# A change to a kernel

A Trainium2 kernel in raw Bass. Each change is traced through the code before it is run; then its result is given, and at the end why.

## The inputs

From the reference program:

~~~python
kernel_name = 'mk_seq_preln_d2_jaxref_r8_88e21c'
~~~

The reference program's inputs, by name, type and shape:

~~~text
L0_attn_x: float32 [16, 256, 128]
L0_attn_W1: float32 [128, 128]
L0_attn_b1: float32 [128]
L0_attn_W2: float32 [128, 16]
L0_attn_b2: float32 [16]
L0_attn_W3: float32 [128, 16]
L0_attn_b3: float32 [16]
L0_attn_A: float32 [128, 16]
L0_ffn_Wr: float32 [128, 9]
L0_ffn_Wg: float32 [9, 128, 352]
L0_ffn_Wu: float32 [9, 128, 352]
L0_ffn_Wd: float32 [9, 352, 128]
L1_attn_Wk: float32 [128, 128]
L1_attn_Wq: float32 [128, 128]
L1_attn_Wv: float32 [128, 128]
L1_attn_Wu: float32 [128, 128]
L1_attn_kln_w: float32 [8]
L1_attn_kln_b: float32 [8]
L1_attn_qln_w: float32 [8]
L1_attn_qln_b: float32 [8]
L1_ffn_centroids: float32 [64, 128]
L1_ffn_expert_biases: float32 [64]
L1_ffn_Ws_up: float32 [128, 64]
L1_ffn_Ws_down: float32 [64, 128]
L1_ffn_W_up: float32 [64, 128, 64]
L1_ffn_W_down: float32 [64, 64, 128]
~~~

## The kernel

This version passes the check below. Parts that the changes do not touch are left out, as marked.

~~~python
from contextlib import ExitStack
import concourse.bass as bass
from concourse import mybir
F32 = mybir.dt.float32
F32R = mybir.dt.float32r
BF16 = mybir.dt.bfloat16
I32 = mybir.dt.int32
ALU = mybir.AluOpType
ACT = mybir.ActivationFunctionType
AX = mybir.AxisListType
ds = bass.ds
P = 128
LN_EPS = 1e-5
BIG = 1.0e30
def apart(eng, passed):
    eng.sem_inc(passed, 1)
class Tickets:
    def __init__(self, eng, sem, base=0):
        self.eng, self.sem, self.base, self.n = eng, sem, base, 0
    def done(self, ins):
        ins.then_inc(self.sem, 1)
        self.n += 1
        return self.n
    def need(self, ticket):
        self.eng.wait_ge(self.sem, self.base + ticket)
    def link(self, ins):
        self.need(self.done(ins))
def bass_two_layers(nc, x, W1, b1, W2, b2, W3, b3, Wr, Wg, Wu, Wd, WkT, WqT, WvT, WuT, kln_w, kln_b, qln_w, qln_b,
                    cent, ebias, Ws_up, Ws_down, W_up, W_down, out):
    B, L, D = x.shape
    T = B * L
    NT = T // P
    N = W2.shape[1]
    M1 = D + 2 * N
    E1, _, I1 = Wg.shape
    JC = -(-I1 // P)
    IP = JC * P
    K1 = 2
    SUB = 4
# ... lines 40 to 48 left out
    with ExitStack() as ctx:
        def sb(name, shape, dt):
            return ctx.enter_context(nc.sbuf_tensor(name, shape, dt))
        def sem(name):
            return ctx.enter_context(nc.semaphore(name))
        ps = ctx.enter_context(nc.psum_tensor("ps", [P, 8, 512], F32))
        bank = [ps[:, i, :] for i in range(8)]
        x_res = sb("x_res", [P, NT, D], F32)
        ident = sb("ident", [P, P], F32)
        eps_c = sb("eps_c", [P, 1], F32)
        RT = 2 * SUB
        NR = NT // RT
# ... lines 61 to 65 left out
        gpi = sb("gpi", [P, NT * K1], I32)
        gps = sb("gps", [P, 2, 2 * K1], I32)
        yg = sb("yg", [P, 4, K1, D], F32)
        first = ExitStack()
        def sb1(name, shape, dt):
            return first.enter_context(nc.sbuf_tensor(name, shape, dt))
# ... lines 72 to 87 left out
        zrow = sb1("zrow", [P, P], F32)
# ... lines 89 to 106 left out
        base = sb1("base", [P, E1], F32)
# ... lines 108 to 139 left out
        E2, F2 = cent.shape[1], W_up.shape[2]
        K2 = 8
        NP2 = E2 * F2 // P
        WC = 512
# ... lines 144 to 157 stand in the diff
        H = 16
        S = D // H
# ... lines 160 to 196 stand in the diff
        nmh = sb2("nmh", [P, 2, H], F32R)
        pt = sb2("pt", [P, 2, 3, 4, P], F32)
        ot = sb2("ot", [P, 2, 4, 2 * P], F32)
        rc = sb2("rc", [P, 2, H], F32)
# ... lines 201 to 211 stand in the diff
        mr = sb("mr", [P, SUB, E2], F32)
        g4 = sb("g4", [P, 6, SUB, E2], F32)
# ... lines 214 to 219 stand in the diff
        hh4 = sb("hh4", [P, 3, TT], F32R)
        hl4 = sb("hl4", [P, 3, TT], F32R)
        oT4 = sb("oT4", [P, TT], F32)
        y4 = sb("y4", [P, 2, SUB, D], F32)
        NU = NP2 + 1
# ... lines 225 to 229 left out
        pool_own, dve_own, act_own = sem("pool_own"), sem("dve_own"), sem("act_own")
        dve_passed, pool_passed = sem("dve_passed"), sem("pool_passed")
# ... lines 232 to 236 left out
        scat = [sem("scat0"), sem("scat1")]
        tails = sem("tails")
        tails_in = sem("tails_in")
# ... lines 240 to 246 left out
        gps_r = sem("batch_rows")
# ... lines 248 to 259 left out
        c_in, c_const, c_w = sem("c_in"), sem("c_const"), sem("c_w")
        act_c, dve_c1, dve_cf = sem("act_c"), sem("dve_c1"), sem("dve_cf")
        xo_r = sem("rows_copied")
        c_mv, c_rs, c_xn, c_xT, c_xh, c_xl, c_z, c_zs, c_cen, c_sq, c_vs, c_rq, c_n, c_wb, c_nh, c_lo, c_dup, c_vp = (
# ... lines 264 to 266 left out
        c_T, c_qT, c_kT, c_S1, c_mx, c_nm, c_T2, c_q2, c_S2, c_P, c_PV, c_OT, c_F1, c_F2, c_F3, c_F4, c_F5, c_F6 = (
# ... lines 268 to 271 left out
        QU = E1 * I1 // (NPIECE // 2 - 1)
        QC = E1 * JC // (NPIECE // 2 - 1)
        stv = std[:, :].rearrange("p (e j d) -> p e j d", e=E1, j=JC)
        stc = std[:, :].rearrange("p (c d) -> p c d", d=D)
        wdf = wd2[:, :, :, :].rearrange("p c h d -> p (c h d)")
        ACT_1, ACT_2, DVE_1, DVE_2 = 5, 1, 22, 28
        SCATTERED = 16 * RT * K1
# ... lines 279 to 284 stand in the diff
        pool_h, u_sg0 = sem("pool_h"), sem("e_silu_shared")
        def rounds(turn):
            for k in range(NR + 1):
                turn(k, k < NR, k > 0)
        def z_of(s):
            return ps[:, 2 + 2 * s:4 + 2 * s, 0:2 * M1].rearrange("p b (a m) -> p b a m", a=2)
# ... lines 291 to 307 left out
                eng.wait_ge(u_hl, t * (NU - NU // 2) + u // 2 + 1)
        def rows(h, n):
            return slice((h % 4) * HW, (h % 4) * HW + n)
        def wait_q2(eng, b, c):
# ... lines 312 to 317 stand in the diff
            return w[:, c, :, :].rearrange("p h s -> p (h s)").unsqueeze(1).broadcast_to([P, 2, D])
        def turns(turn, eng):
            for i in range(-3, B):
                turn(i, i // 2, i % 2, 0 <= i < B, 1 <= i <= B, -1 <= i < B - 1, -2 <= i < B - 2, -3 <= i < B - 3, i < B - 4)
        block = ctx.enter_context(nc.Block())
        @block.sync
        def _(sp_):
            for i in range(4):
                n = NT // 4
                sp_.dma_start(x_res[:, i * n:(i + 1) * n, :], x_tok[:, i * n:(i + 1) * n, :]).then_inc(x_in[i], 16)
            for o, src in ((0, W1), (D, W2), (D + N, W3)):
                sp_.dma_start(w123[:, o:o + src.shape[1]], src).then_inc(small_in, 16)
            for r in range(2):
                for o, src in ((0, b1), (D, b2), (D + N, b3)):
                    n = src.shape[0]
                    sp_.dma_start(bias[:, r, o:o + n],
                                  src.rearrange("(a n) -> a n", a=1).broadcast_to([P, n])).then_inc(small_in, 16)
            sp_.dma_start(wr_s[:, :], Wr).then_inc(small_in, 16)
            for dst, src, arrived in ((stg, Wg, wg_in), (stu, Wu, wu_in)):
                sp_.dma_start(dst[:, :].rearrange("p (e i) -> p e i", e=E1), src.rearrange("e d i -> d e i")).then_inc(arrived, 16)
            for j in range(JC - 1):
                sp_.dma_start(stv[:, :, j, :], Wd[:, j * P:(j + 1) * P, :].rearrange("e p d -> p e d")).then_inc(wd_in, 16)
            sp_.dma_start(stv[0:R1, :, JC - 1, :],
                          Wd[:, (JC - 1) * P:I1, :].rearrange("e p d -> p e d")).then_inc(wd_in, 16)
            def load_block(b, u):
                src = sp_.value_load(blk_src[0:1, ds(b, 1)], min_val=0, max_val=(E1 - 1) * REG + T)
                sp_.dma_start(xb[:, u, :], xs[ds(src, P), :]).then_inc(xb_in[u], 16)
            for u in range(4):
                sp_.sem_inc(ys_out[u], 16)
            def store_block(b, u):
                sp_.wait_ge(yb_r, b + 1)
                sp_.dma_start(ys[ds(b * P, P), :], yb[:, u, :]).then_inc(ys_out[u], 16)
            sp_.wait_ge(tails, 1)
            for e in range(E1):
                first_row = sp_.value_load(tail[0:1, e:e + 1], min_val=0, max_val=(E1 - 1) * REG + T)
                sp_.dma_start(xs[ds(first_row, P), :], zrow[:, :]).then_inc(tails_in, 16)
            sp_.wait_ge(list_ready, 1)
            for s in range(2):
                sp_.wait_ge(scat[s], SCATTERED * (NR // 2))
# ... lines 357 to 362 stand in the diff
                if b >= 2:
                    store_block(b - 2, b - 2)
            with sp_.Fori(1, NBLK // 4 - 1) as it:
                for u in range(4):
                    b = it * 4 + u
                    sp_.wait_ge(xT_r, b + 1)
                    load_block(b + 4, u)
                    store_block(b - 2, (u - 2) % 4)
            for b in range(NBLK - 6, NBLK):
# ... lines 372 to 382 stand in the diff
            sp_.dma_start(ebi[:, :], ebias.rearrange("(a n) -> a n", a=1).broadcast_to([P, E2])).then_inc(sh_in, 16)
            PC = WC // D
            for c in range(NC):
                if c >= 2:
                    sp_.wait_ge(wd_done, c - 1)
                for q in range(PC):
                    pair = (c % (NC // 2)) * PC + q
                    dst = wst[:, c % 2, q * D:(q + 1) * D]
# ... lines 391 to 393 left out
                    else:
                        sp_.dma_start(dst, W_down[2 * pair:2 * pair + 2].rearrange("two f d -> (two f) d")).then_inc(w_in[c % 2], 16)
            for p in range(2):
                sp_.sem_inc(o_out[p], 16)
            for t in range(T // TT):
                sp_.wait_ge(u_y, t + 1)
                sp_.dma_start(out_tok[:, t * SUB:(t + 1) * SUB, :], y4[:, t % 2, :, :]).then_inc(o_out[t % 2], 16)
            for p in range(2):
                sp_.wait_ge(o_out[p], 16 * ((T // TT) // 2 + 1))
        @block.gpsimd
        def _(pool):
# ... lines 405 to 417 left out
            own.done(pool.affine_select(out=ident[:, :], in_=ident[:, :], compare_op=ALU.not_equal, fill=1.0,
                                        base=0, pattern=[[-1, P]], channel_multiplier=1))
            own.done(pool.affine_select(out=trif[:, :], in_=trif[:, :], compare_op=ALU.is_gt, fill=0.0,
                                        base=0, pattern=[[1, P]], channel_multiplier=-1))
# ... lines 422 to 425 left out
            def scatter_round(r):
# ... lines 427 to 429 left out
                for j in range(RT):
                    for c in range(K1):
                        pool.indirect_dma_start(
                            out=xs, out_offset=bass.IndirectOffsetOnAxis(ap=posi[:, r % 2, j, c:c + 1], axis=0),
                            in_=xo[:, r % 2, j, :], in_offset=None).then_inc(scat[r % 2], 16)
            for r in range(NR):
                scatter_round(r)
# ... lines 437 to 449 stand in the diff
                    for c in range(K1):
                        pool.indirect_dma_start(
                            out=yg[:, 2 * p + u, c, :], out_offset=None, in_=ys,
                            in_offset=bass.IndirectOffsetOnAxis(ap=gps[:, p, u * K1 + c:u * K1 + c + 1], axis=0),
# ... lines 454 to 477 stand in the diff
                                       op=ALU.mult).then_inc(c_n, 1)
                    pool.wait_ge(c_n, b * 2 + n)
                    pool.tensor_tensor(nq[:, 1, :, cols], nq[:, 0, :, cols], over_both(lnw, c), op=ALU.mult).then_inc(pool_w, 1)
                    pool.wait_ge(pool_w, b * 2 + n)
                    pool.tensor_tensor(nq[:, 0, :, cols], nq[:, 1, :, cols], over_both(lnb, c), op=ALU.add).then_inc(c_wb, 1)
            def p1_low(b, p):
                if not isinstance(b, int) or b >= 2:
# ... lines 485 to 491 stand in the diff
                                       dst[:, p, :, :, 0:S].bitcast(F32), op=ALU.subtract).then_inc(c_lo, 1)
            def p2_pool(b, p):
                if not isinstance(b, int) or b >= 2:
                    pool.wait_ge(c_PV, (b - 1) * 4)
                    apart(pool, pool_passed)
                pool.tensor_copy(vp[:, p, :, :, 0:S],
                                 zs[:, p, :, 2 * D:3 * D].rearrange("p u (h s) -> p u h s", h=H)).then_inc(c_vp, 1)
            def parts(c, p, loads):
                pool.wait_ge(w_in[p], loads)
                apart(pool, pool_passed)
                pool.tensor_copy(wh[:, ds(c * WC, WC)], wst[:, p, :]).then_inc(pool_h, 1)
                pool.wait_ge(pool_h, c + 1)
                apart(pool, pool_passed)
                pool.tensor_tensor(wl[:, ds(c * WC, WC)], wst[:, p, :], wh[:, ds(c * WC, WC)].bitcast(F32),
                                   op=ALU.subtract).then_inc(wd_done, 1)
            def shared_parts():
                pool.wait_ge(sh_in, 16 * 4)
                for rows_, cols in ((slice(0, P), slice(0, F2)), (slice(0, F2), slice(F2, F2 + D))):
                    pool.tensor_copy(shh[rows_, cols], shf[rows_, cols]).then_inc(sh_done, 1)
                pool.wait_ge(sh_done, 2)
                for rows_, cols in ((slice(0, P), slice(0, F2)), (slice(0, F2), slice(F2, F2 + D))):
                    pool.tensor_tensor(shl[rows_, cols], shf[rows_, cols], shh[rows_, cols].bitcast(F32),
                                       op=ALU.subtract).then_inc(sh_done, 1)
            def expert_rows():
                pool.tensor_tensor(id64[:, :], ident[:, 0:E2], ident[:, E2:2 * E2], op=ALU.add).then_inc(d_const, 1)
# ... lines 517 to 519 left out
                apart(pool, pool_passed)
                pool.tensor_copy(selr[:, :, :], id64[:, :].unsqueeze(2).broadcast_to([P, E2, F2])).then_inc(d_const, 1)
            def pool_turn(i, half, p, E, F, M, P1, G, A):
                if isinstance(i, int) and i == -3:
# ... lines 524 to 532 stand in the diff
                    parts(i, p, (half + 1) * (16 * WC // D))
                if P1:
                    p1_pool(i + 2, p)
                    p1_low(i + 2, p)
# ... lines 537 to 541 left out
            def pool_tile(t, p, before, N, S):
                for u in range(1, NU, 2):
                    pool.wait_ge(u_hh, t * NU + u + 1)
                    apart(pool, pool_passed)
                    pool.tensor_tensor(hl4[:, u % 3, :], h4[:, u % 3, :], hh4[:, u % 3, :].bitcast(F32),
                                       op=ALU.subtract).then_inc(u_hlp, 1)
            tiles_of(pool, pool_tile)
        @block.scalar
        def _(act):
# ... lines 551 to 558 left out
            def copy_T(dst, first_bank, ready, made, n, s):
                act.wait_ge(made, 2 * n + s + 1)
                act.activation(dst[:, s, :, :].rearrange("p k d -> p (k d)"), bank[first_bank + s][:, :],
                               ACT.Copy).then_inc(ready, 1)
            def w_high(k, arrived, n, src, hi):
                act.wait_ge(arrived, 16 * n)
                act.activation(hi, src, ACT.Copy).then_inc(w_hi, 1)
            def act_round(k, one, two):
                own1, own2 = Tickets(act, act_own, k * ACT_1), Tickets(act, act_own2, (k - 1) * ACT_2)
                r = k - 1
                cols, chunks = slice(r * QU, r * QU + QU), slice(r * QC, r * QC + QC)
# ... lines 570 to 589 left out
                if two:
# ... lines 591 to 594 left out
                    for s in range(2):
                        act.activation(xo[:, r % 2, s * SUB:(s + 1) * SUB, :], xm[:, s, :, :], ACT.Copy).then_inc(xo_r, 1)
# ... lines 597 to 602 left out
            def x_hi(b, v):
                act.wait_ge(xT_r, b + 1)
                act.activation(xbh[:, v, :], bank[0][:, 0:D], ACT.Copy).then_inc(xh_r, 1)
# ... lines 606 to 608 left out
            def h_hi(b, v):
                act.wait_ge(hT_r, b + 1)
                act.activation(hh[:, v, :], bank[2 + v][:, 0:IP], ACT.Copy).then_inc(hh_r, 1)
# ... lines 612 to 625 left out
                    x_hi(b + 1, (b + 1) % 2)
                if b < NBLK:
                    silu(b, b % 2)
                h_hi(b - 1, (b - 1) % 2)
# ... lines 630 to 637 stand in the diff
                act.wait_ge(act_d, n + 1)
                act.activation(rstd[:, p, :], lnv[:, p, :], ACT.Exp, scale=-0.5).then_inc(d_rs, 1)
            def x4_T(n, p):
                act.wait_ge(d_T, n + 1)
                act.activation(xnT4[:, :, :].rearrange("p k t -> p (k t)"), x4_bank(n)[:, :], ACT.Copy).then_inc(d_Tc, 1)
# ... lines 643 to 645 left out
            def x4_weights(n, p):
                act.wait_ge(d_cT, n + 1)
                act.activation(cwT[:, p, :], x4_bank(n)[:, :], ACT.Copy).then_inc(d_cw, 1)
            def act_turn(i, half, p, E, F, M, P1, G, A):
                if i == -3:
                    act.preload_act_table_set(TABLE)
                b1, b2 = i + 1, i + 2
                def exp(g):
                    if E:
# ... lines 655 to 657 left out
                        act.activation(pt[:, g % 2, 0:2, :, :].rearrange("p b j k -> p (b j k)"),
                                       ps[:, 0:2, :].rearrange("p b k -> p (b k)"), ACT.Exp).then_inc(c_P, 1)
                        act.activation(pt[:, g % 2, 2, :, :].rearrange("p j k -> p (j k)"), bank[2], ACT.Exp).then_inc(c_P, 1)
                def out_copy(g):
                    if E:
                        act.wait_ge(c_PV, i * 4 + g + 1)
                        act.activation(ot[:, p, g, :], bank[6][:, 0:2 * P], ACT.Copy).then_inc(c_OT, 1)
                def q2_copy(b, c):
                    act.wait_ge(c_T2, 2 * b + c + 1)
                    act.activation(q2T[:, 2 * c:2 * c + 2, :].rearrange("p g t -> p (g t)"), bank[7], ACT.Copy).then_inc(
                        c_q2 if c else c_q2d, 1)
                def z_copy(u):
                    if P1:
# ... lines 671 to 677 stand in the diff
                    if P1:
                        act.wait_ge(c_zs, 2 * b2 + u + 1)
                        act.activation(csq[:, u, :], zs[:, p, u, 0:2 * D], ACT.Square).then_inc(c_sq, 1)
                if M:
                    act.wait_ge(c_T3, b1 + 1)
                    act.activation(kz[rows(0, KR), 1 - p, :, 0, :], two_banks(3, rows(0, KR)), ACT.Copy)
                if P1:
                    act.wait_ge(c_xT, b2 + 1)
                    act.activation(xch[:, :, :], bank[7][:, 0:2 * P].rearrange("p (u t) -> p u t", u=2),
                                   ACT.Copy).then_inc(c_xh, 1)
                if M:
# ... lines 689 to 691 left out
                    act.wait_ge(c_T, b1 + 1)
                    act.activation(qT[:, :, :], two_banks(5, rows(0, P)), ACT.Copy).then_inc(c_qT, 1)
# ... lines 694 to 712 left out
                if P1:
                    act.wait_ge(c_vs, b2 + 1)
                    act.activation(rql[:, :, :], vsm[:, :, :], ACT.Ln, bias=eps_c[:, 0:1], scale=1.0 / S).then_inc(act_c2, 1)
                    act.wait_ge(act_c2, b2 + 1)
                    act.activation(rq[:, :, :], rql[:, :, :], ACT.Exp, scale=-0.5).then_inc(c_rq, 1)
                exp(2)
                if i == B - 1:
# ... lines 720 to 727 stand in the diff
                    act.wait_ge(c_F3, i)
                    act.activation(ooT[:, :, :], bank[7][:, 0:2 * P].rearrange("p (u t) -> p u t", u=2),
                                   ACT.Copy).then_inc(c_F4, 1)
                exp(3)
                if M:
                    q2_copy(b1, 0)
# ... lines 734 to 748 left out
            def e_hi(t, u):
# ... lines 750 to 752 left out
                else:
                    act.wait_ge(u_h, t * NP2 + u)
# ... lines 755 to 758 left out
                act.activation(hh4[r, u % 3, :], h4[r, u % 3, :], ACT.Copy).then_inc(u_hh, 1)
# ... lines 760 to 788 left out
        def _(dve):
# ... lines 790 to 818 left out
            def dve_round(k, one, two):
# ... lines 820 to 891 left out
                cols, chunks = slice((r - 1) * QU, r * QU), slice((r - 1) * QC, r * QC)
# ... lines 893 to 951 left out
                made = times_x(0)
# ... lines 953 to 961 left out
                made = times_x(1)
# ... lines 963 to 1024 left out
            def y_out(b, u, again):
# ... lines 1026 to 1028 left out
                dve.tensor_reduce(yb[:, u, :], bank[1][:, 0:2 * D].rearrange("p (h d) -> p d h", h=2),
                                  axis=AX.X, op=ALU.add).then_inc(yb_r, 1)
# ... lines 1031 to 1053 left out
            def add_rows(b, p, loads):
                for u in range(2):
                    dve.wait_ge(yg_in[2 * p + u], loads)
                for c in range(K1):
                    for u in range(2):
                        t = ds(2 * b + u, 1)
                        if c == 1:
                            dve.wait_ge(x2_half, 2 * b + u + 1)
                        dve.scalar_tensor_tensor(x_res[:, t, :], yg[:, 2 * p + u, c:c + 1, :], wgt[:, t, c],
                                                 x_res[:, t, :], ALU.mult, ALU.add).then_inc(x2_half if c == 0 else x2_r, 1)
# ... lines 1064 to 1078 stand in the diff
                ins = dve.tensor_scalar(dst[:, c, :, :], ln8[:, j, :].unsqueeze(1).broadcast_to([P, H, S]),
                                        scale if c == 0 else 1.0, None, ALU.mult)
                if j % 2:
                    ins.then_inc(c_w, 1)
            def x4_stats(n, p):
                own = Tickets(dve, dve_s, n * DVE_S)
# ... lines 1085 to 1088 left out
            def routing(n, p):
# ... lines 1090 to 1096 left out
                def high():
                    dve.wait_ge(d_Tc, n + 1)
                    apart(dve, dve_passed)
                    own.done(dve.tensor_copy(xh4[:, p, :], flat(xnT4[:, :, :])))
                def low():
                    own.need(1)
                    dve.tensor_tensor(xl4[:, p, :], flat(xnT4[:, :, :]), xh4[:, p, :].bitcast(F32),
                                      op=ALU.subtract).then_inc(d_hl, 1)
                def affinity():
                    dve.wait_ge(d_af, n + 1)
                    dve.tensor_copy(af[:, :, :], x4_bank(n)[:, 0:SUB * E2].rearrange("p (k e) -> p k e", e=E2)).then_inc(d_afc, 1)
# ... lines 1108 to 1133 left out
                def weights():
# ... lines 1135 to 1137 left out
                    dve.tensor_tensor(cs[:, :, E2:2 * E2], g4[:, 5, :, :], cwh[:, :, :].bitcast(F32),
                                      op=ALU.subtract).then_inc(d_cs, 1)
                    assert own.n == DVE_D, own.n
                return [norm, high, low, affinity, biased, largest, replaced, chosen, sigmoid,
                        then(lambda: dve.reciprocal(g4[:, 3, :, :], g4[:, 2, :, :])),
                        then(lambda: dve.tensor_tensor(g4[:, 4, :, :], g4[:, 3, :, :], g4[:, 1, :, :], op=ALU.mult)),
                        then(lambda: dve.tensor_reduce(s4[:, 0, :], g4[:, 4, :, :], axis=AX.X, op=ALU.add)),
                        then(lambda: dve.tensor_scalar(s4[:, 1, :], s4[:, 0, :], 1e-8, None, ALU.add)),
                        then(lambda: dve.reciprocal(s4[:, 2, :], s4[:, 1, :])),
                        then(lambda: dve.tensor_tensor(g4[:, 5, :, :], g4[:, 4, :, :],
# ... lines 1148 to 1153 stand in the diff
                    if F:
                        dve.wait_ge(c_F1, 2 * i - 1 + u)
                        o = bank[7][:, :].rearrange("p (h w) -> p h w", w=HW)
                        dve.reciprocal(rc[:, u, :], o[:, :, S]).then_inc(dve_cf, 1)
                        dve.wait_ge(dve_cf, 2 * i - 1 + u)
                        dve.tensor_tensor(oo[:, u, :].rearrange("p (h s) -> p h s", h=H), o[:, :, 0:S],
                                          rc[:, u, :].unsqueeze(2).broadcast_to([P, H, S]), op=ALU.mult).then_inc(c_F2, 1)
# ... lines 1161 to 1168 stand in the diff
                    hs = slice(8 * c, 8 * c + 8)
                    dve.wait_ge(c_mx, b1 * 4 + 2 * c + 2)
                    dve.tensor_scalar(nmh[:, :, hs], nm[:, :, hs], 0.0, None, ALU.add).then_inc(dve_nm, 1)
                    dve.wait_ge(dve_nm, b1 * 2 + c + 1)
                    dve.tensor_copy(qs[:, 1 - p, :, hs, KS], nmh[:, :, hs].bitcast(F32))
                    dve.tensor_tensor(qs[:, 1 - p, :, hs, KS + 1], nm[:, :, hs], nmh[:, :, hs].bitcast(F32),
                                      op=ALU.subtract).then_inc(c_nm, 1)
# ... lines 1176 to 1187 stand in the diff
                                      xch[:, :, :].bitcast(F32), op=ALU.subtract).then_inc(c_xl, 1)
                if M:
                    for j in range(KA + 1, 4):
                        ins = dve.tensor_copy(kz[rows(j, KR), 1 - p, :, j, :], two_banks(3, rows(j, KR)))
# ... lines 1192 to 1206 left out
                if G:
                    dve.wait_ge(c_rs, b3 + 1)
                    for u in range(2):
                        ins = dve.tensor_scalar(xc[:, u:u + 1, :], x_res[:, ds(b3 * 2 + u, 1), :], cmv[:, u, 0:1],
                                                crs[:, u:u + 1], ALU.subtract, ALU.mult)
                    ins.then_inc(c_xn, 1)
                if P1:
# ... lines 1214 to 1219 stand in the diff
                if i == B - 1:
                    x4_stats(0, 0)
                    dve.wait_ge(c_vp, B)
                    first_norm()
# ... lines 1224 to 1242 left out
                if F:
                    dve.wait_ge(c_F5, i)
                    t = ds((i - 1) * 2, 2)
                    dve.tensor_tensor(x_res[:, t, :], bank[7][:, 0:2 * D].rearrange("p (u d) -> p u d", u=2),
                                      x_res[:, t, :], op=ALU.add).then_inc(c_F6, 1)
# ... lines 1248 to 1302 left out
        def _(pe):
# ... lines 1304 to 1313 left out
            def pe_round(k, one, two):
# ... lines 1315 to 1334 left out
                if two:
                    pe.wait_ge(sl2, r + 1)
                    o = bank[6][:, 16 * SUB:16 * SUB + (RT + 1) * E1]
                    pe.matmul(o[:, 0:RT * E1], tri[:, :], sel[:, :, :].rearrange("p t e -> p (t e)"), start=True, stop=False,
                              skip_group_check=True)
# ... lines 1340 to 1383 left out
            pe.wait_ge(w_hi, 3 * (NR - 1))
            pe.wait_ge(w_lo, 3 * (NR - 1))
# ... lines 1386 to 1388 left out
            for b in range(NBLK + 2):
# ... lines 1390 to 1393 left out
                if b + 1 < NBLK:
                    expert[b + 1] = expert_of(b + 1)
                if 1 <= b <= NBLK:
                    h_T(b - 1, (b - 1) % 2)
# ... lines 1398 to 1404 stand in the diff
                    pe.wait_ge(u_y, free)
                for k in range(SUB):
                    ins = pe.transpose(x4_bank(n)[:, k * P:(k + 1) * P], xm4[:, k, :], ident[:, :])
                ins.then_inc(d_T, 1)
# ... lines 1409 to 1418 left out
            def pe_turn(i, half, p, E, F, M, P1, G, A):
                b1, b2 = i + 1, i + 2
                def turned(src, q, first_bank, groups):
                    for g in groups:
                        o = bank[first_bank + (g - groups[0]) // 2][:, (g % 2) * 2 * P:(g % 2 + 1) * 2 * P]
                        for u in range(2):
                            ins = pe.matmul(o, src[:, q, u, 4 * g:4 * g + 4, :].rearrange("p h w -> p (h w)"),
                                            idr[:, 1 - u:3 - u, :].rearrange("p a k -> p (a k)"),
                                            start=u == 0, stop=u == 1)
# ... lines 1428 to 1435 stand in the diff
                            o = bank[c].rearrange("p (j k) -> p j k", j=2)
                            pe.matmul(o[:, :, 0:P], identb[:, :], msk[:, 1, 0:2, :], start=True, stop=False,
                                      skip_group_check=True)
                            for j in range(2):
                                pe.matmul(o[:, j, :], kz[:, p, g, 2 * c + j, 0:P], q2T[:, g, :], start=False, stop=True,
                                          skip_group_check=True)
                        if g > 0 or i > 0:
                            pe.wait_ge(c_P, (i * 4 + g) * 2)
                        pe.matmul(bank[2], identb[:, :], msk[:, 1, :, :], start=True, stop=False, skip_group_check=True)
                        for j in range(4):
                            ins = pe.matmul(bank[2][:, j * P:(j + 1) * P], kz[:, p, g, j, P:2 * P], q2T[:, g, P:2 * P],
                                            start=False, stop=True, skip_group_check=True)
# ... lines 1448 to 1467 stand in the diff
                    if E:
                        pe.wait_ge(c_P, (i * 4 + g) * 2 + 1)
                        if g == 0:
                            pe.wait_ge(c_vp, i + 1)
                            if M:
                                pe.wait_ge(c_qT, b1 + 1)
# ... lines 1474 to 1498 left out
                def qkv(u):
                    if P1:
                        if u:
                            pe.wait_ge(c_zs, 2 * b2 + 1)
                        else:
                            pe.wait_ge(c_xl, b2 + 1)
                        o = bank[7][:, 0:3 * D]
                        pe.matmul(o, xch[:, u, :], wqh[:, :], start=True, stop=False)
                        pe.matmul(o, xch[:, u, :], wql[:, :], start=False, stop=False)
                        pe.matmul(o, xcl[:, u, :], wqh[:, :], start=False, stop=True).then_inc(c_z, 1)
# ... lines 1509 to 1522 stand in the diff
                    if not isinstance(i, int) or i > 0:
                        pe.wait_ge(c_F6, i)
                    elif i > -2:
                        pe.wait_ge(c_zs, 2 * b2)
# ... lines 1527 to 1531 left out
                if M:
                    if not isinstance(i, int) or i > 0:
                        pe.wait_ge(c_OT, i * 4)
                    pe.wait_ge(c_dup, b1 * 2 + 2)
                    pe.wait_ge(c_lo, b1 * 2 + 2)
                    turned(qs, 1 - p, 5, range(4)).then_inc(c_T, 1)
# ... lines 1538 to 1696 left out
    for i, (shape, dtype) in enumerate(_OUTS):
# ... lines 1698 to 1703 left out
~~~

## The check

Each version is built for the chip and then run in the instruction-level simulator with its race detector on. The run must end, and the outputs must be finite and agree with the reference within bounds. A version can fail by a data race, a semaphore race, a deadlock, NaN or inf, wrong values, a read of memory that it has not written, or a refusal by the build. The simulator fills memory that was never written with NaN and refuses most reads of bytes that still belong to an earlier tile. The race detector takes semaphore waits and drains, with what follows from them, as order. Queue order serves between TensorE's matmuls and transposes, except in the row-tile case below; on another engine it does not order a compute instruction's write after an earlier compute instruction's read, whatever the distance. It also counts as data races, when nothing orders them, two engines on one PSUM bank and 32-partition quadrant, reads included; two matmuls from different row tiles of one tiling mode into one bank and quadrant; and two Pool instructions in which different Q7 cores both read or both write the same 16 partitions, the cores being counted from each operand's start partition. A wait on an engine's compute instruction covers its earlier compute instructions. Most reads of SBUF or PSUM bytes last written under another tensor's name are refused, padding included.

## Change 1, to the kernel above

~~~diff
--- before.py
+++ after.py
@@ -144,14 +144,16 @@
         TT = 4 * P
         NC = (E2 * F2 + NP2 * D) // WC
         assert NC == B and 2 * F2 == P
-        wh = sb("wh", [P, E2 * F2 + NP2 * D], F32R)
-        wl = sb("wl", [P, E2 * F2 + NP2 * D], F32R)
-        wst = sb("wst", [P, 2, WC], F32)
-        shf = sb("shf", [P, F2 + D], F32)
-        shh = sb("shh", [P, F2 + D], F32R)
-        shl = sb("shl", [P, F2 + D], F32R)
-        cen_s = sb("cen_s", [P, E2], F32)
-        ebi = sb("ebi", [P, E2], F32)
+        def high(name, shape, dt):
+            return ctx.enter_context(nc.sbuf_tensor(name, shape, dt, side="right"))
+        wh = high("wh", [P, E2 * F2 + NP2 * D], F32R)
+        wl = high("wl", [P, E2 * F2 + NP2 * D], F32R)
+        wst = high("wst", [P, 2, WC], F32)
+        shf = high("shf", [P, F2 + D], F32)
+        shh = high("shh", [P, F2 + D], F32R)
+        shl = high("shl", [P, F2 + D], F32R)
+        cen_s = high("cen_s", [P, E2], F32)
+        ebi = high("ebi", [P, E2], F32)
         attn = ExitStack()
         def sb2(name, shape, dt):
             return attn.enter_context(nc.sbuf_tensor(name, shape, dt))
@@ -160,37 +162,37 @@
         HW = 32
         KA, QA = 2, 2
         KS = 3 * S
+        KR = KS + 2
         wqkv = sb2("wqkv", [P, 3 * D], F32)
         wqh = sb2("wqh", [P, 3 * D], F32R)
         wql = sb2("wql", [P, 3 * D], F32R)
-        ln8 = sb2("ln8", [P, 4, S], F32)
         lnw = sb2("lnw", [P, 2, H, S], F32)
         lnb = sb2("lnb", [P, 2, H, S], F32)
+        ln8 = sb2("ln8", [P, 4, S], F32)
+        ms = sb2("ms", [P, 2 * H], F32)
+        ks = sb2("ks", [P, 2, 2, H, HW], F32R)
+        qs = sb2("qs", [P, 2, 2, H, HW], F32R)
+        idr = sb2("idr", [P, 3, P], F32R)
+        xc = sb2("xc", [P, 2, D], F32)
+        xch = sb2("xch", [P, 2, P], F32R)
+        xcl = sb2("xcl", [P, 2, P], F32R)
+        zs = sb2("zs", [P, 2, 2, 3 * D], F32)
+        kz = sb2("kz", [P, 2, 4, 4, 2 * P], F32R)
+        vp = sb2("vp", [P, 2, 2, H, S + 1], F32)
+        identb = sb2("identb", [P, P], BF16)
+        mskf = sb2("mskf", [P, 2, P], F32)
+        msk = sb2("msk", [P, 2, 4, P], BF16)
+        wuT = sb2("wuT", [P, D], F32)
         cst = sb2("cst", [P, 2, 6], F32)
         cmv = sb2("cmv", [P, 2, 2], F32)
         cln = sb2("cln", [P, 2], F32)
         crs = sb2("crs", [P, 2], F32)
-        xc = sb2("xc", [P, 2, D], F32)
-        xch = sb2("xch", [P, 2, P], F32R)
-        xcl = sb2("xcl", [P, 2, P], F32R)
-        zs = sb2("zs", [P, 2, 2, 3 * D], F32)
-        ms = sb2("ms", [P, 2 * H], F32)
         csq = sb2("csq", [P, 2, 2 * D], F32)
         vsm = sb2("vsm", [P, 2, 2 * H], F32)
         rql = sb2("rql", [P, 2, 2 * H], F32)
         rq = sb2("rq", [P, 2, 2 * H], F32)
         nq = sb2("nq", [P, 2, 2, 2 * D], F32)
-        ks = sb2("ks", [P, 2, 2, H, HW], F32R)
         qT = sb2("qT", [P, 4, 2 * P], F32R)
-        KR = KS + 2
-        kz = sb2("kz", [P, 2, 4, 4, 2 * P], F32R)
-        identb = sb2("identb", [P, P], BF16)
-        idr = sb2("idr", [P, 3, P], F32R)
-        mskf = sb2("mskf", [P, 2, P], F32)
-        msk = sb2("msk", [P, 2, 4, P], BF16)
-        qs = sb2("qs", [P, 2, 2, H, HW], F32R)
-        wuT = sb2("wuT", [P, D], F32)
-        vp = sb2("vp", [P, 2, 2, H, S + 1], F32)
         q2T = sb2("q2T", [P, 4, 2 * P], F32R)
         id64 = sb2("id64", [P, E2], F32)
         nm = sb2("nm", [P, 2, H], F32)
@@ -201,11 +203,8 @@
         oo = sb2("oo", [P, 2, D], F32)
         ooT = sb2("ooT", [P, 2, P], F32)
         attn.close()
-        xh4 = sb("xh4", [P, 2, TT], F32R)
-        xl4 = sb("xl4", [P, 2, TT], F32R)
-        cwT = sb("cwT", [P, 2, TT], F32R)
+        xm4 = sb("xm4", [P, SUB, D], F32)
         xnT4 = sb("xnT4", [P, SUB, P], F32)
-        xm4 = sb("xm4", [P, SUB, D], F32)
         af = sb("af", [P, SUB, E2], F32)
         bi = sb("bi", [P, SUB, E2], F32)
         m8 = sb("m8", [P, SUB, 8], F32)
@@ -214,6 +213,9 @@
         s4 = sb("s4", [P, 3, SUB], F32)
         cwh = sb("cwh", [P, SUB, E2], F32R)
         cs = sb("cs", [P, SUB, 2 * E2], F32)
+        xh4 = sb("xh4", [P, 2, TT], F32R)
+        xl4 = sb("xl4", [P, 2, TT], F32R)
+        cwT = sb("cwT", [P, 2, TT], F32R)
         selr = sb("selr", [P, E2, F2], F32R)
         sg4 = sb("sg4", [P, 3, TT], F32)
         h4 = sb("h4", [P, 3, TT], F32)
@@ -279,6 +281,7 @@
         DVE_S, DVE_D = 4, 19
         c_q2d, c_kz, c_T3 = sem("q2_T_copied_dve"), sem("k_T_spread"), sem("k_T")
         act_own2, dve_own2 = sem("act_own2"), sem("dve_own2")
+        k_first = sem("first_k_rows")
         dve_ln = sem("dve_ln")
         pool_w, act_c2, dve_nm = sem("pool_w"), sem("act_c2"), sem("dve_nm")
         u_hlp = sem("e_hl_pool")
@@ -312,6 +315,8 @@
             eng.wait_ge(c_q2 if c else c_q2d, b + 1)
         def two_banks(b, r):
             return ps[r, b:b + 2, :].rearrange("p a (g t) -> p (a g) t", g=2)
+        def scores_q_bank(i, g):
+            return 0 if i < 0 and g % 2 else 3
         def heads4(v, c):
             return v[:, :, c * D:(c + 1) * D].rearrange("p u (h s) -> p u h s", h=H)
         def over_both(w, c):
@@ -357,6 +362,11 @@
             sp_.wait_ge(tails_in, 16 * E1)
             for b in range(4):
                 load_block(b, b)
+            for j, w in enumerate((WqT, WkT, WvT)):
+                sp_.dma_start(wqkv[:, j * D:(j + 1) * D], w).then_inc(c_in, 16)
+            sp_.dma_start(wuT[:, :], WuT).then_inc(c_in, 16)
+            for j, w in enumerate((qln_w, kln_w, qln_b, kln_b)):
+                sp_.dma_start(ln8[:, j, :], w.rearrange("(a n) -> a n", a=1).broadcast_to([P, S])).then_inc(c_in, 16)
             for b in range(4):
                 sp_.wait_ge(xT_r, b + 1)
                 load_block(b + 4, b)
@@ -372,11 +382,6 @@
                 store_block(b, b % 4)
             for u in range(4):
                 sp_.wait_ge(ys_out[u], 16 * (NBLK // 4 + 1))
-            for j, w in enumerate((WqT, WkT, WvT)):
-                sp_.dma_start(wqkv[:, j * D:(j + 1) * D], w).then_inc(c_in, 16)
-            sp_.dma_start(wuT[:, :], WuT).then_inc(c_in, 16)
-            for j, w in enumerate((qln_w, kln_w, qln_b, kln_b)):
-                sp_.dma_start(ln8[:, j, :], w.rearrange("(a n) -> a n", a=1).broadcast_to([P, S])).then_inc(c_in, 16)
             sp_.dma_start(shf[:, 0:F2], Ws_up).then_inc(sh_in, 16)
             sp_.dma_start(shf[0:F2, F2:F2 + D], Ws_down).then_inc(sh_in, 16)
             sp_.dma_start(cen_s[:, :], cent).then_inc(sh_in, 16)
@@ -437,13 +442,40 @@
             pool.wait_ge(tails, 1)
             pool.memset(hb[:, :, :], 0.0).then_inc(consts, 1)
             pool.wait_ge(gp_r, 1)
+            own = Tickets(pool, pool_own, own.n)
+            own.done(pool.memset(identb[:, :], 0.0))
+            own.done(pool.memset(mskf[:, :, :], 0.0))
+            own.done(pool.memset(ks[:, :, :, :, :].bitcast(F32), 0.0))
+            own.done(pool.memset(qs[:, :, :, :, :].bitcast(F32), 0.0))
+            own.done(pool.memset(kz[:, 0, :, :, :].bitcast(F32), 0.0))
+            own.done(pool.memset(kz[:, 1, :, :, :].bitcast(F32), 0.0))
+            own.done(pool.memset(vp[:, :, :, :, S:S + 1], 1.0))
+            own.done(pool.memset(idr[:, 0, :].bitcast(F32), 0.0))
+            own.done(pool.memset(idr[:, 2, :].bitcast(F32), 0.0))
+            own.done(pool.tensor_copy(idr[:, 1, :], ident[:, :]))
+            own.need(own.n)
+            own.done(pool.affine_select(out=identb[:, :], in_=identb[:, :], compare_op=ALU.not_equal, fill=1.0,
+                                        base=0, pattern=[[-1, P]], channel_multiplier=1))
+            own.done(pool.affine_select(out=mskf[:, 0, :], in_=mskf[:, 0, :], compare_op=ALU.is_ge, fill=-BIG,
+                                        base=0, pattern=[[-1, P]], channel_multiplier=1))
+            own.done(pool.affine_select(out=mskf[:, 1, :], in_=mskf[:, 1, :], compare_op=ALU.is_ge, fill=-BIG,
+                                        base=0, pattern=[[1, P]], channel_multiplier=-1))
+            own.done(pool.memset(ks[:, :, :, :, KS:KS + 2].bitcast(F32), 1.0))
+            own.need(own.n)
+            for which in range(2):
+                for j in range(4):
+                    own.done(pool.tensor_copy(msk[:, which, j, :], mskf[:, which, :]))
+            for b in range(2):
+                pool.tensor_copy(gps[:, b, :], gpi[:, b * 2 * K1:(b + 1) * 2 * K1]).then_inc(gps_r, 1)
+            own.need(own.n)
+            pool.sem_inc(c_const, 1)
             for u in range(4):
                 pool.wait_ge(ys_out[u], 16 * (NBLK // 4 + 1))
             def gather(b, p):
-                if not isinstance(b, int) or b >= 2:
+                if b >= 2:
                     pool.wait_ge(x2_r, 2 * b - 2)
                     apart(pool, pool_passed)
-                pool.tensor_copy(gps[:, p, :], gpi[:, ds(b * (2 * K1), 2 * K1)]).then_inc(gps_r, 1)
+                    pool.tensor_copy(gps[:, p, :], gpi[:, ds(b * (2 * K1), 2 * K1)]).then_inc(gps_r, 1)
                 pool.wait_ge(gps_r, b + 1)
                 apart(pool, pool_passed)
                 for u in range(2):
@@ -454,24 +486,12 @@
                         ).then_inc(yg_in[2 * p + u], 16)
             gather(0, 0)
             gather(1, 1)
-            own = Tickets(pool, pool_own, own.n)
-            own.done(pool.memset(identb[:, :], 0.0))
-            own.done(pool.memset(mskf[:, :, :], 0.0))
-            own.done(pool.memset(ks[:, :, :, :, :].bitcast(F32), 0.0))
-            own.done(pool.memset(vp[:, :, :, :, S:S + 1], 1.0))
-            own.need(own.n)
-            own.done(pool.affine_select(out=identb[:, :], in_=identb[:, :], compare_op=ALU.not_equal, fill=1.0,
-                                        base=0, pattern=[[-1, P]], channel_multiplier=1))
-            own.done(pool.affine_select(out=mskf[:, 0, :], in_=mskf[:, 0, :], compare_op=ALU.is_ge, fill=-BIG,
-                                        base=0, pattern=[[-1, P]], channel_multiplier=1))
-            own.done(pool.affine_select(out=mskf[:, 1, :], in_=mskf[:, 1, :], compare_op=ALU.is_ge, fill=-BIG,
-                                        base=0, pattern=[[1, P]], channel_multiplier=-1))
-            own.done(pool.memset(ks[:, :, :, :, KS:KS + 2].bitcast(F32), 1.0))
-            own.need(own.n)
-            pool.sem_inc(c_const, 1)
             def p1_pool(b, p):
                 pool.wait_ge(c_rq, b + 1)
-                for n, c in ((1, 1), (2, 0)):
+                if b == 0:
+                    for made in (c_n, pool_w, c_wb):
+                        pool.sem_inc(made, 1)
+                for n, c in ((2, 0),) if b == 0 else ((1, 1), (2, 0)):
                     cols = slice(c * D, (c + 1) * D)
                     pool.tensor_tensor(heads4(nq[:, 0, :, :], c), heads4(zs[:, p, :, :], c),
                                        rq[:, :, c * H:(c + 1) * H].unsqueeze(3).broadcast_to([P, 2, H, S]),
@@ -485,7 +505,9 @@
                     pool.wait_ge(c_T2, 2 * b - 2)
                     apart(pool, pool_passed)
                     pool.memset(qs[:, p, :, :, KS:KR].bitcast(F32), 0.0)
-                for n, dst, c, o in ((1, ks, 1, S), (2, qs, 0, 2 * S)):
+                if b == 0:
+                    pool.sem_inc(c_lo, 1)
+                for n, dst, c, o in ((2, qs, 0, 2 * S),) if b == 0 else ((1, ks, 1, S), (2, qs, 0, 2 * S)):
                     pool.wait_ge(c_nh, b * 2 + n)
                     apart(pool, pool_passed)
                     pool.tensor_tensor(dst[:, p, :, :, o:o + S], heads4(nq[:, 0, :, :], c),
@@ -524,9 +546,6 @@
                     return
                 if A:
                     gather(i + 4, p)
-                if isinstance(i, int) and i == -2:
-                    for zeros in (qs[:, :, :, :, :], kz[:, 0, :, :, :], kz[:, 1, :, :, :]):
-                        pool.memset(zeros.bitcast(F32), 0.0).then_inc(c_const, 1)
                 if M:
                     p2_pool(i + 1, 1 - p)
                 if E:
@@ -630,8 +649,8 @@
             act.wait_ge(c_in, 16 * 8)
             act.wait_ge(c_cen, 1)
             act.activation(wqh[:, :], wqkv[:, :], ACT.Copy).then_inc(c_w, 1)
-            act.activation(idr[:, 1, :], ident[:, :], ACT.Copy).then_inc(c_w, 1)
-            act.wait_ge(c_w, 6)
+            act.wait_ge(c_w, 4)
+            act.wait_ge(c_const, 1)
             def x4_rstd(n, p):
                 act.wait_ge(d_mv, n + 1)
                 act.activation(lnv[:, p, :], mv[:, p, :, 1], ACT.Ln, bias=eps_c[:, 0:1]).then_inc(act_d, 1)
@@ -671,7 +690,10 @@
                         act.wait_ge(c_z, 2 * b2 + u + 1)
                         act.activation(zs[:, p, u, :], bank[7][:, 0:3 * D], ACT.Copy).then_inc(c_zs, 1)
                 def doubled(n, dst, c, again):
-                    act.wait_ge(c_wb, b2 * 2 + n)
+                    if b2 == 0 and n == 1:
+                        act.wait_ge(k_first, 3)
+                    else:
+                        act.wait_ge(c_wb, b2 * 2 + n)
                     act.activation(dst[:, p, :, :, 0:S], heads4(nq[:, 0, :, :], c), ACT.Copy).then_inc(c_nh, 1)
                     act.activation(dst[:, p, :, :, again:again + S], heads4(nq[:, 0, :, :], c), ACT.Copy).then_inc(c_dup, 1)
                 def squares(u):
@@ -720,8 +742,6 @@
                     x4_exp(0, 0)
                     x4_rstd(1, 1)
                 out_copy(2)
-                if isinstance(i, int) and i == -2:
-                    act.wait_ge(c_const, 4)
                 if P1:
                     doubled(1, ks, 1, 2 * S)
                 if F:
@@ -1064,15 +1084,14 @@
             for u in range(4):
                 dve.wait_ge(ys_out[u], 16 * (NBLK // 4 + 1))
             dve.sem_inc(c_F6, 1)
-            dve.memset(idr[:, 0, :].bitcast(F32), 0.0)
-            dve.memset(idr[:, 2, :].bitcast(F32), 0.0).then_inc(c_w, 1)
+            dve.wait_ge(c_const, 1)
             dve.wait_ge(c_in, 16 * 8)
             own = Tickets(dve, dve_c1)
             wqk = wqkv[:, 0:2 * D].rearrange("p (g s) -> p g s", s=S)
             own.link(dve.tensor_reduce(ms[:, :], wqk, axis=AX.X, op=ALU.add))
             dve.scalar_tensor_tensor(wqk, ms[:, :].unsqueeze(2).broadcast_to([P, 2 * H, S]), -1.0 / S, wqk,
                                      ALU.mult, ALU.add).then_inc(c_cen, 1)
-            dve.wait_ge(c_w, 3)
+            dve.wait_ge(c_w, 1)
             dve.tensor_tensor(wql[:, :], wqkv[:, :], wqh[:, :].bitcast(F32), op=ALU.subtract).then_inc(c_w, 1)
             scale = 1.0 / float(S) ** 0.5
             for j, (dst, c) in enumerate(((lnw, 0), (lnw, 1), (lnb, 0), (lnb, 1))):
@@ -1148,6 +1167,19 @@
                                                        s4[:, 2, :].unsqueeze(2).broadcast_to([P, SUB, E2]), op=ALU.mult)),
                         then(lambda: dve.tensor_scalar(cwh[:, :, :], g4[:, 5, :, :], 0.0, None, ALU.add)),
                         weights]
+            def first_keys():
+                cols = slice(D, 2 * D)
+                dve.wait_ge(c_rq, 1)
+                dve.tensor_tensor(heads4(nq[:, 0, :, :], 1), heads4(zs[:, 0, :, :], 1),
+                                  rq[:, :, H:2 * H].unsqueeze(3).broadcast_to([P, 2, H, S]), op=ALU.mult).then_inc(k_first, 1)
+                dve.wait_ge(k_first, 1)
+                dve.tensor_tensor(nq[:, 1, :, cols], nq[:, 0, :, cols], over_both(lnw, 1), op=ALU.mult).then_inc(k_first, 1)
+                dve.wait_ge(k_first, 2)
+                dve.tensor_tensor(nq[:, 0, :, cols], nq[:, 1, :, cols], over_both(lnb, 1), op=ALU.add).then_inc(k_first, 1)
+                dve.wait_ge(c_nh, 1)
+                apart(dve, dve_passed)
+                dve.tensor_tensor(ks[:, 0, :, :, S:2 * S], heads4(nq[:, 0, :, :], 1), ks[:, 0, :, :, 0:S].bitcast(F32),
+                                  op=ALU.subtract).then_inc(k_first, 1)
             def dve_turn(i, half, p, E, F, M, P1, G, A):
                 b1, b2 = i + 1, i + 2
                 def attended(u):
@@ -1161,8 +1193,9 @@
                 def maxima(g):
                     if M:
                         dve.wait_ge(c_S1, b1 * 4 + g + 1)
-                        for u, o in ((0, bank[3].rearrange("p (j k) -> p j k", j=4)),
-                                     (1, ps[:, 4:6, :].rearrange("p b (j k) -> p (b j) k", j=2))):
+                        f = scores_q_bank(i, g)
+                        for u, o in ((0, bank[f].rearrange("p (j k) -> p j k", j=4)),
+                                     (1, ps[:, f + 1:f + 3, :].rearrange("p b (j k) -> p (b j) k", j=2))):
                             ins = dve.tensor_reduce(nm[:, u, 4 * g:4 * g + 4], o, axis=AX.X, op=ALU.max, negate=True)
                         ins.then_inc(c_mx, 1)
                 def place_maxima(c):
@@ -1176,12 +1209,6 @@
                 if M:
                     dve.wait_ge(c_T3, b1 + 1)
                     dve.tensor_copy(kz[rows(KA, KR), 1 - p, :, KA, :], two_banks(3, rows(KA, KR)))
-                if isinstance(i, int) and i == -2:
-                    dve.wait_ge(c_const, 1)
-                    for which in range(2):
-                        for j in range(4):
-                            ins = dve.tensor_copy(msk[:, which, j, :], mskf[:, which, :])
-                    ins.then_inc(c_w, 1)
                 if P1:
                     dve.wait_ge(c_xh, b2 + 1)
                     dve.tensor_tensor(xcl[:, :, :], bank[7][:, 0:2 * P].rearrange("p (u t) -> p u t", u=2),
@@ -1214,6 +1241,8 @@
                     dve.wait_ge(c_sq, b2 * 2 + 2)
                     dve.tensor_reduce(vsm[:, :, :], csq[:, :, :].rearrange("p u (g s) -> p u g s", s=S),
                                       axis=AX.X, op=ALU.add).then_inc(c_vs, 1)
+                if i == -2:
+                    first_keys()
                 maxima(1)
                 if M:
                     place_maxima(0)
@@ -1398,7 +1427,8 @@
                 if b >= 2:
                     down(b - 2, b % 2, expert.pop(b - 2))
             pe.wait_ge(c_in, 16 * 8)
-            pe.wait_ge(c_w, 6)
+            pe.wait_ge(c_w, 4)
+            pe.wait_ge(c_const, 1)
             def x4_turned(n, free):
                 pe.wait_ge(d_xn, n + 1)
                 if free is not None:
@@ -1428,8 +1458,10 @@
                     return ins
                 def scores_k(g):
                     if E:
-                        if g > 0 or not isinstance(i, int) or i > 0:
+                        if g > 0 or i > 0:
                             pe.wait_ge(c_P, (i * 4 + g) * 2 - 1)
+                        else:
+                            pe.wait_ge(c_mx, 4)
                         if g % 2 == 0:
                             wait_q2(pe, i, g // 2)
                         for c in range(2):
@@ -1448,20 +1480,22 @@
                         ins.then_inc(c_S2, 1)
                 def scores_q(g):
                     if M:
+                        f = scores_q_bank(i, g)
                         if g > 0:
-                            pe.wait_ge(c_mx, b1 * 4 + g)
+                            if i >= 0 or g >= 2:
+                                pe.wait_ge(c_mx, b1 * 4 + g - (1 if i < 0 else 0))
                         else:
                             pe.wait_ge(c_qT, b1 + 1)
                             pe.wait_ge(c_kz, b1 + 1)
                             pe.wait_ge(c_kT, b1 + 1)
-                        pe.matmul(bank[3], identb[:, :], msk[:, 0, :, :], start=True, stop=False, skip_group_check=True)
-                        pe.matmul(bank[3].rearrange("p (j k) -> p j k", j=4), qT[:, g, 0:P], kz[:, 1 - p, g, :, 0:P],
+                        pe.matmul(bank[f], identb[:, :], msk[:, 0, :, :], start=True, stop=False, skip_group_check=True)
+                        pe.matmul(bank[f].rearrange("p (j k) -> p j k", j=4), qT[:, g, 0:P], kz[:, 1 - p, g, :, 0:P],
                                   start=False, stop=True, skip_group_check=True)
                         for c in range(2):
-                            o = bank[4 + c].rearrange("p (j k) -> p j k", j=4)
+                            o = bank[f + 1 + c].rearrange("p (j k) -> p j k", j=4)
                             pe.matmul(o[:, 1:4:2, :], identb[:, :], msk[:, 0, 0:2, :], start=True, stop=False,
                                       skip_group_check=True)
-                            ins = pe.matmul(bank[4 + c].rearrange("p (j k) -> p j k", j=2), qT[:, g, P:2 * P],
+                            ins = pe.matmul(bank[f + 1 + c].rearrange("p (j k) -> p j k", j=2), qT[:, g, P:2 * P],
                                             kz[:, 1 - p, g, 2 * c:2 * c + 2, :], start=False, stop=True, skip_group_check=True)
                         ins.then_inc(c_S1, 1)
                 def values(g):
@@ -1509,14 +1543,13 @@
                 def with_maxima(q, b, c):
                     pe.wait_ge(c_nm, 2 * b + c + 1)
                     turned(qs, q, 7, (2 * c, 2 * c + 1)).then_inc(c_T2, 1)
-                if isinstance(i, int) and i == -1:
-                    pe.wait_ge(c_const, 1)
-                    pe.wait_ge(c_w, 7)
                 if M:
                     pe.wait_ge(c_dup, b1 * 2 + 1)
-                    pe.wait_ge(c_lo, b1 * 2 + 1)
-                    if not isinstance(i, int) or i > -1:
-                        pe.wait_ge(c_mx, b1 * 4)
+                    if i == -1:
+                        pe.wait_ge(k_first, 4)
+                    else:
+                        pe.wait_ge(c_lo, b1 * 2 + 1)
+                        pe.wait_ge(c_mx, b1 * 4 if i > 0 else 3)
                     turned(ks, 1 - p, 3, range(4)).then_inc(c_T3, 1)
                 if P1:
                     pe.wait_ge(c_xn, b2 + 1)
~~~

### Trace

1. Hunks, in order.
 - `wh` to `ebi` move to `side="right"`.
 - The `attn` buffers are reordered. `xm4`, `xh4`, `xl4`, `cwT` move among the last-phase buffers. `k_first` is new.
 - `scores_q_bank` gives PSUM banks 0-2 for odd `g` when `i < 0`, otherwise 3-5.
 - SP: the eight `c_in` loads move before the block loop.
 - Pool: constants move before the `ys_out` waits, with `idr`, `kz`, `qs`, `msk` and two `gps` copies. `c_const` ends at 1. For `b == 0` Pool skips the key half and increments `c_n`, `pool_w`, `c_wb`, `c_lo` instead.
 - ACT, DVE, PE: `c_w` ends at 4. DVE gains `first_keys`. The `c_mx` waits change.

2. Sizes. `id64` gives E2 = 64, and `2 * F2 == P` gives F2 = 64. So NP2 = 32, `wh` is 8192 words (32 KiB), and B = NC = 16. The right side holds about 70 KiB. The `attn` set is of the order of 100 KiB, and `x_res` (T = 4096) is 16 KiB. The same buffers were live together before, so no growth shows. The total of `first` is left out, but it is closed before these allocations.

3. Do the new `attn` offsets clash with the last-phase tensors that reuse them? `xm4` now takes bytes 0-2048 of the region, over `wqkv` and part of `wqh`. Its writer appears to be `first_norm()`, after `dve.wait_ge(c_vp, B)`. `c_vp` follows the last `c_zs`, which follows the last `c_z`, the last PE read of `wqh`. `xnT4` (2048-4096, over `wqh`, `wql`) is written after `d_T`, later still. `mr` and `g4` fall on `lnb`, `ln8`, `ms`, `ks`, which are read only earlier; `xh4` falls on `qs`, and `xl4` on `qs`, `idr`. `selr` keeps its offset (28864-45248), now over `zs` and `kz`; formerly it covered `ks`, `qT`, `kz`. The call of `expert_rows` is left out, but overlap with `kz` already existed.

4. Do the early writes land on live expert buffers? SP's `wqkv` load follows `tails`, `list_ready`, the scatter waits and `tails_in`; Pool's memsets follow `tails` and `gp_r`. The early-written tensors all lie in the first ~73 KB of the region; `cst`, `csq`, `nq`, `qT`, written only later, come after it. The declarations of `first` (lines 72-139) are mostly left out, so which of them lie below 73 KB stays open.

5. Pool constants. Ten instructions are ticketed, then `own.need(own.n)`, then the selects, then another need, then eight `msk` copies and a need, then `pool.sem_inc(c_const, 1)`. Every read of `identb` and `mskf` follows a completion wait, and `sem_inc` follows one too. F32R is written by `tensor_copy`, as `wh` is. None of the operands is in PSUM. Readers: ACT, DVE and PE each wait `c_const` 1, so the removed waits for 4, for `c_w` 7 and in turn -2 are covered.

6. `gps`: two copies raise `gps_r` to 2. `gather(0, 0)` needs 1, `gather(1, 1)` needs 2, and `gather(2, 0)` copies and needs 3. Counts agree.

7. `c_w`: `wqh` 1, `wql` 1, and two at odd `j` make 4. DVE waits for 1 before `wql`; only ACT's increment can meet it. ACT and PE wait for 4. `c_in` still has 3 + 1 + 4 = 8 loads.

8. `first_keys` at i = -2, p = 0. Could the engines block each other? DVE has issued `c_vs`; ACT then gives `c_rq` 1. DVE multiplies twice and adds (`k_first` 1, 2, 3, with waits on 1 and 2). ACT's `doubled(1)` waits for 3, writes `ks` 0:S, and `c_nh` becomes 1. DVE waits for that and subtracts, making 4. Between `c_rq` and `doubled(1)` the printed ACT work is off at i = -2. PE at i = -1 waits `k_first` 4. The chain ends.

9. Does DVE see `lnw` and `lnb`, which it wrote itself? `c_rq` comes from ACT, which waited `c_w` 4, so the wait carries their completion. DVE uses `nq` columns D:2D, while Pool uses 0:D.

10. At b = 1 Pool rewrites `nq` columns D:2D. It waits `c_rq` 2, which follows `c_vs` 2, a DVE instruction after `first_keys`. The wait covers DVE's earlier reads, and ACT's too. Ordered.

11. Substitute increments. For `c_n`, Pool adds 1, the q product adds 1, and the wait is for 2. `pool_w` is alike. ACT's `doubled(2)` needs `c_wb` 2, so the real product is required. For `c_lo`, Pool adds 1 and then the `qs` subtraction; PE needs 2 for `qs`. The key low part no longer reaches PE through `c_lo`, but `k_first` 4 carries it. No wait can be met by the substitute alone.

12. PSUM at i = -1 (b1 = 0).
 - g = 0 writes banks 3-5 after `c_qT`, `c_kz`, `c_kT`.
 - g = 1 writes 0-2 with no wait. E is false, so no ACT `exp` reads there. The expert readers are behind `c_w` 4: DVE's increments come after its block work and ACT's after its own.
 - g = 2 writes 3-5 after `c_mx` 0 + 2 - 1 = 1, which is maxima(0).
 - g = 3 writes 0-2 after `c_mx` 2, which is maxima(1).

 DVE reads `bank[f]` and `ps[:, f + 1:f + 3]`, the same banks.

13. i = 0. The transposes into 3-4 wait `c_mx` 3, which is maxima(2), the last reader of 3-5. `scores_k(0)` writes 0-1 and then 2; its new `pe.wait_ge(c_mx, 4)` covers maxima(3) on 0-2. `scores_q` at i = 0 uses bank 3 again, and g = 1 waits for 4 + 1. In a middle turn (i = 7) the transposes wait `c_mx` 32, as before. At i = 15 M is false.

14. Weighing. Every printed wait on the new paths has its producer. The riskiest access is g = 3's write with `scores_k(0)` after it on banks 0-2, closed by `c_mx` 2 and 4. The remainder is the unprinted layout of `first` under the early Pool memsets and SP loads. If that fails, a data race or overwritten expert data would show. The forecast is a pass.

Verdict before the run: it passes the check (chance of passing: 70 in 100).

### Result

The version failed with a data race.

~~~text
RaceCondition: Single-core race (core 0)
WRITE(ks) without proper synchronization with prior op READ(zrow) that updates tails_in to 144, but this WRITE only waited on tails_in >= 0. The prior op is SDMA packets on HWDGE queue of SP (qSPDynamicHW) engines 0,1,2,3,4,5,6,7,8,9,10,11,12,13,14,15 (#27 on engine 0).
Prior Instruction I-201 :  SP DMACopy out=[dt.float32@xs_set:R[SP_tmp_199][[128, 128], [1, 128]], R64[SP_bcreg1_lo:SP_bcreg1_hi]] in=[dt.float32@zrow_set:[[128, 128], [1, 128]], R64[SP_bcreg1_lo:SP_bcreg1_hi]] queue=qSPDynamicHW mode=Copy oob_is_err=True cce_op=AluOpType.bypass single_packet=False ant_dge_precooked=True  update:S[tails_in]+=16
Current Instruction I-818 :  PL Memset out=[dt.float32@ks_set:[[2048, 128], [1, 2048]]] mode=Const constant=0  update:S[pool_own]++1
~~~

## Trying a fix

The prior access is an SP DMA: it copies `zrow` into `xs` and takes `tails_in` to 144, the ninth increment of 16. The current one is Pool's memset of `ks`, which has waited for no count of `tails_in`. `zrow` belongs to `first`, so `ks` reuses its bytes. Pool's `tails` wait only precedes these DMAs, as it does on SP, and `gp_r` evidently follows none of them. The change set this off by moving `own.done(pool.memset(ks[:, :, :, :, :].bitcast(F32), 0.0))` ahead of the `ys_out` waits, which had covered the DMAs. Pool needs the full `16 * E1` before its first constant. Its scatters' reads of `xo` and `posi` are likewise no longer covered; SP waits for both `scat` totals before its loads, so Pool should too. One place guards every early memset.

~~~diff
--- before.py
+++ after.py
@@ -443,4 +443,7 @@
             pool.memset(hb[:, :, :], 0.0).then_inc(consts, 1)
             pool.wait_ge(gp_r, 1)
+            for s in range(2):
+                pool.wait_ge(scat[s], SCATTERED * (NR // 2))
+            pool.wait_ge(tails_in, 16 * E1)
             own = Tickets(pool, pool_own, own.n)
             own.done(pool.memset(identb[:, :], 0.0))
~~~

The `E1` copies bring `tails_in` to exactly `16 * E1`, so every read of `zrow` ends before the first memset. SP issues them after `tails` alone, and all scatters are already issued, so the new waits close no cycle. The counts are those SP already uses. What remains is the left-out layout of `first`: the large `kz` or `qs` may cover a tensor that another engine still reads in the last round or in the block loop. Chance of passing: 70 in 100.

The patched version passed the check.

The run confirms that the patched version passes in the simulator; it was not run on a chip. The patch cures the `zrow` fault through the full `tails_in` count. The two `scat` waits rest on left-out declarations of `xo` and `posi`, were not tested alone and may be more order than needed. Pool's constants can no longer overlap the tail copies or the last scatters. Placing the waits just before the `ks` memset would also guard `zrow`.

## Why change 1 failed

The rule that decides the case is the check's, and the Trainium skill's page on DMA agrees: a DMA's data is settled only at its full completion count. Before the change, the memset followed `pool.wait_ge(ys_out[u], 16 * (NBLK // 4 + 1))`, and SP's stores behind those counts come after its own `sp_.wait_ge(tails_in, 16 * E1)`. The change also moved `ks` to a lower address, by sending `wh` to `ebi` to the right side and reordering the `attn` buffers. By the sizes in the diff and the overlap in the report, `ks` at its old address, behind `wh` to `ebi`, shared no bytes with `zrow`.

On a chip the order is open too. Damage is unclear: this memset writes 0.0 and `zrow` appears to hold zeros, though `ks[..., KS:KS + 2]` soon becomes 1.0 (not run).

The trace in hindsight. Step 4 went wrong. It recorded that SP's load follows `tails_in` while "Pool's memsets follow `tails` and `gp_r`", then left the matter as an open layout question. The asymmetry was the finding. `zrow = sb1(...)` is printed in `first`, its DMA readers are printed on SP, and no printed Pool wait before the memsets covers their completion.

The removed protection was also visible: step 1 noted the move of the constants without listing what the `ys_out` waits carried. Step 5 checked that later reads of the constants were ordered, not that the memsets came after earlier reads of the bytes. Step 14 then called the writes to banks 0-2 the riskiest access, which was wrong, and forecast a pass with this risk as a remainder.

The offsets behind step 4 recount correctly: `ks` begins 6912 bytes into the region and `wuT` ends at 72960. Step 11's counts and the PSUM counts of steps 12 and 13 stand.

To carry over. When a write into a region reused from a closed allocation is moved earlier, list each access to the old tensors, DMAs included, that may still be running, and require an order after its completion. For a DMA a wait for its full completion count gives that order, made directly or carried by another wait that follows it, as the `ys_out` waits did here; a wait on the signal that lets the DMA start is no substitute.
